# A change to a kernel

A Trainium2 kernel in raw Bass. Each change is traced through the code before it is run; then its result is given, and at the end why.

## The inputs

From the reference program:

~~~python
kernel_name = 'mk_flamingo_gated_d1_seqx_r8_277a4f'
~~~

The reference program's inputs, by name, type and shape:

~~~text
x: float32 [8, 256, 256]
ctx_2048: float32 [8, 64, 256]
g_xattn: float32 [1]
g_ffn: float32 [1]
L0_xattn_ln_w: float32 [256]
L0_xattn_ln_b: float32 [256]
L0_xattn_wq: float32 [2048, 256]
L0_xattn_wq_scale: float32 []
L0_xattn_q_in_scale: float32 [256]
L0_xattn_wqx: float32 [2048, 256]
L0_xattn_wqx_scale: float32 []
L0_xattn_qx_in_scale: float32 [256]
L0_xattn_wk: float32 [1024, 256]
L0_xattn_wk_scale: float32 []
L0_xattn_k_in_scale: float32 [256]
L0_xattn_wv: float32 [1024, 256]
L0_xattn_wv_scale: float32 []
L0_xattn_v_in_scale: float32 [256]
L0_xattn_w_kv_x: float32 [2048, 256]
L0_xattn_qln_w: float32 [128]
L0_xattn_qln_b: float32 [128]
L0_xattn_kln_w: float32 [128]
L0_xattn_kln_b: float32 [128]
L0_xattn_qxln_w: float32 [128]
L0_xattn_qxln_b: float32 [128]
L0_xattn_kxln_w: float32 [128]
L0_xattn_kxln_b: float32 [128]
L0_xattn_wproj: float32 [256, 4096]
L0_xattn_proj_w_scale: float32 []
L0_xattn_proj_in_scale: float32 []
L0_xattn_proj_smooth: float32 [4096]
L0_ffn_gate_w: float32 [8, 256]
L0_ffn_w1: float32 [8, 256, 176]
L0_ffn_w3: float32 [8, 256, 176]
L0_ffn_w2: float32 [8, 176, 256]
L0_ffn_sw1: float32 [256, 352]
L0_ffn_sw3: float32 [256, 352]
L0_ffn_sw2: float32 [352, 256]
~~~

## The kernel

This version passes the check below. Parts that the changes do not touch are left out, as marked.

~~~python
from contextlib import ExitStack
import concourse.bass as bass
from concourse import mybir
F32 = mybir.dt.float32
F16 = mybir.dt.float16
BF16 = mybir.dt.bfloat16
U16 = mybir.dt.uint16
ALU = mybir.AluOpType
ACT = mybir.ActivationFunctionType
AX = mybir.AxisListType
P = 128
B, S, SC, H = 8, 256, 64, 256
G, HPG, D = 8, 2, 128
NH = G * HPG
HC = H // P
ST = S // P
E, I, SHARED = 8, 176, 352
IT = E * I + SHARED
FC = -(-IT // P)
FLAST = IT - (FC - 1) * P
EC = E * I // P
STEPS = B * G
LAGS = 5
# ... lines 24 to 27 left out
FSTEPS = NBLK * FC
FLAG = 2
EPS = 1e-5
SMSCALE = D ** -0.5
WSCALE = 256.0
Q8 = 1.0 / 256.0
# ... lines 34 to 44 stand in the diff
NVEC = C_SM + 2 * NH
S_WQ, S_WQX, S_WK, S_WV, S_PIN, S_PW, S_GX, S_GF = range(8)
def build(nc, x, wallT, wpT, w1T, w3T, w2s, gateT, ctxT, vecs, scal, ident, expert_rows, out):
    ctx = ExitStack()
    with ctx:
        def sb(name, shape, dt):
            return ctx.enter_context(nc.sbuf_tensor(name, shape, dt))
        def sem(name):
# ... lines 53 to 62 stand in the diff
        qmap = sb("qmap", [P, 4], F32)
        rins = sb("rins", [P, 8], F32)
        rsm = sb("rsm", [P, 2 * NH], F32)
        wsrow = sb("wsrow", [P, NU], F32)
# ... lines 67 to 73 stand in the diff
        erev = sb("erev", [P, NT, E], F32)
        hold_cell = sb("hold_cell", [P, HOLDS], F32)
        xs = sb("xs", [P, (B + 1) * ST, H], F32)
        ctx_hi = sb("ctx_hi", [P, HC, (B + 1) * SC], F16)
        ctx_lo = sb("ctx_lo", [P, HC, (B + 1) * SC], F16)
        cx_hi = sb("cx_hi", [P, HC, SC], F16)
        cx_lo = sb("cx_lo", [P, HC, SC], F16)
# ... lines 81 to 95 left out
        sq = sb("sq", [P, 2, NU, D], F32)
        ss = sb("ss", [P, 2, NU], F32)
# ... lines 98 to 106 left out
        pT = sb("pT", [P, 2, 3, HPG * S], F32)
        v = sb("v", [P, G, ST, D], F32)
        vx = sb("vx", [P, G, D], F32)
# ... lines 110 to 118 stand in the diff
        w1_lo, w3_lo, w2_lo = (flo[:, k * WF:(k + 1) * WF] for k in range(3))
        sel = fhi[0:2 * E, 3 * WF:3 * WF + EC * P]
        fstage = [sq[:, :, :, :].rearrange("p a u d -> p (a u d)"), raw[:, :, :, :].rearrange("p a u d -> p (a u d)")]
# ... lines 122 to 138 left out
        ld_vec, ld_x0, ld_x, ld_ctx, ld_rows, ld_wp = (sem("ld_" + n) for n in ("vec", "x0", "x", "ctx", "rows", "wp"))
        ld_w = [sem("ld_w0"), sem("ld_w1")]
        ld_ffn = [sem("ld_ffn0"), sem("ld_ffn1")]
        exps_set, tanh_done, consts = sem("exps_set"), sem("tanh_done"), sem("consts")
        w_summed, w_scaled, w_centred, w_hi_done, w_lo_done = (sem("w_" + n) for n in (
            "summed", "scaled", "centred", "hi_done", "lo_done"))
        ctx_hi_done = sem("ctx_hi_done")
        fr_st, fr_var, fr_rs, fr_z1, fr_z2, fr_T, fr_ln, fr_y, fr_q, fr_xq = (sem("fr_" + n) for n in (
            "st", "var", "rs", "z1", "z2", "T", "ln", "y", "q", "xq"))
        ta_st, ta_var, ta_rs, ta_z, ta_T, ta_hi, ta_lo = (sem("ta_" + n) for n in ("st", "var", "rs", "z", "T", "hi", "lo"))
        mm_q0, mm_q1, mm_kv, mm_x, mm_qT, mm_qxT, mm_kT, mm_s0, mm_s1, mm_sx, mm_p0, mm_p1, mm_px, mm_core, mm_xo, \
            mm_out = (sem("mm_" + n) for n in "q0 q1 kv x qT qxT kT s0 s1 sx p0 p1 px core xo out".split())
        a_q0, a_q1, a_kv, a_x, a_kT, a_e0, a_e1, a_ex, a_core, a_xo = (
            sem("a_" + n) for n in "q0 q1 kv x kT e0 e1 ex core xo".split())
        d_ss, d_var, d_qT, d_qxT, d_m0, d_m1, d_mx, d_rl, d_p0, d_p1, d_px, d_clip, d_rnd, d_cq, d_x1 = (
            sem("d_" + n) for n in "ss var qT qxT m0 m1 mx rl p0 p1 px clip rnd cq x1".split())
        g_rstd, g_u, g_norm = sem("g_rstd"), sem("g_u"), sem("g_norm")
        f_whi, f_wlo, f_lgm, f_lg, f_rt, f_ex, f_cwm, f_cw, f_cwT, f_cwTs, f_h, f_g, f_bc, f_silu, f_a, f_b, f_ahi, \
            f_alo, f_y, f_out, f_stored = (sem("f_" + n) for n in (
                "whi wlo lgm lg rt ex cwm cw cwT cwTs h g bc silu a b ahi alo y out stored").split())
        def done(eng, s, step):
            if isinstance(step, int) and step < 0:
                return
            eng.wait_ge(s, step + 1)
        def live(step, steps=STEPS):
            return not isinstance(step, int) or 0 <= step < steps
        def tile(buf, i):
# ... lines 166 to 173 stand in the diff
            kind, k = ffn_pieces[i]
            if kind != "w2":
                return [(P, 0, IT, k * FC * P)]
            n = W2H if k == 0 else FC - 1 - W2H
            return [(P, 0, n * H, k * W2H * H)] + ([(FLAST, n * H, H, (FC - 1) * H)] if k else [])
        block = ctx.enter_context(nc.Block())
        @block.sync
        def _(sp):
            xt = x.rearrange("(t p) h -> p t h", p=P)
            sp.dma_start(xs[:, 0:ST, :], xt[:, 0:ST, :]).then_inc(ld_x0, 16)
# ... lines 184 to 198 stand in the diff
                if i < 2:
                    sp.wait_ge(d_ss if i == 0 else mm_kT, STEPS)
                else:
                    sp.wait_ge(f_wlo, i - 1)
                dst, lsem = fstage[i % 2], ld_ffn[i % 2]
                if kind == "w2":
# ... lines 205 to 207 left out
                    if k == 1:
                        sp.dma_start(dst[0:FLAST, n * H:(n + 1) * H], w2s[(FC - 1) * P:IT, :]).then_inc(lsem, 16)
                else:
                    srcw = w1T if kind == "w1" else w3T
                    sp.dma_start(dst[:, 0:IT], srcw[k * P:(k + 1) * P, :]).then_inc(lsem, 16)
            ot = out.rearrange("(t p) h -> p t h", p=P)
            with sp.Fori(0, NBLK) as blk:
                done(sp, f_out, blk)
                sp.dma_start(ot[:, bass.ds(blk * BT, BT), :], yout).then_inc(f_stored, 16)
            sp.wait_ge(f_stored, 16 * NBLK)
        @block.tensor
        def _(pe):
            def split3(o, lh, ll, rh, rl_, start=True, stop=True):
                nc.tensor.matmul(o, lh, rh, start=start, stop=False)
                nc.tensor.matmul(o, lh, rl_, start=False, stop=False)
                return nc.tensor.matmul(o, ll, rh, start=False, stop=stop)
            def proj(o, kind, rows, col, n):
                for c in range(HC):
                    l = xq[:, kind, c, rows]
                    nc.tensor.matmul(o, l, w_hi[:, c, col:col + n], start=(c == 0), stop=False)
                    last = nc.tensor.matmul(o, l, w_lo[:, c, col:col + n], start=False, stop=(c == HC - 1))
                return last
            def transpose_tokens(src, s):
                for c in range(HC):
                    for t in range(ST):
                        last = nc.tensor.transpose(T1[:, c * S + t * P:c * S + (t + 1) * P], src[:, t, c * P:(c + 1) * P],
                                                   idt[:, :])
# ... lines 235 to 247 stand in the diff
                        done(pe, a_kT, n); done(pe, d_qT, n)
                        done(pe, a_ex, n - 1)
                    else:
                        done(pe, a_e1, n - 1)
                    for t in range(ST):
                        last = nc.tensor.matmul(o[:, t * S:(t + 1) * S], qT[:, p, 0, h, t * P:(t + 1) * P], kT[:, p, 0:S],
                                                start=True, stop=True)
                    last.then_inc(s, 1)
                def scores_cross(n, p):
                    done(pe, d_qxT, n)
                    done(pe, a_e0, n)
# ... lines 259 to 264 stand in the diff
                def project_q(n, t):
                    o, s = (A0, mm_q0) if t == 0 else (A1, mm_q1)
# ... lines 267 to 294 stand in the diff
                    if k == 0:
# ... lines 296 to 302 stand in the diff
                    for h in range(HPG):
                        for t in range(ST):
                            last = nc.tensor.transpose(o[:, h * S + t * P:h * S + (t + 1) * P],
                                                       raw[:, p, UQ + t * 2 * HPG + k * HPG + h, :], idt[:, :])
                    last.then_inc(s, 1)
                def transpose_k(n, p):
# ... lines 309 to 311 left out
                    nc.tensor.transpose(T1[:, S:KT], raw[0:SC, p, UKX, :], idt[0:SC, 0:SC]).then_inc(mm_kT, 1)
                def transpose_p(n, p, k):
# ... lines 314 to 318 left out
                            done(pe, d_qxT, n + 1)
                    else:
# ... lines 321 to 331 stand in the diff
                def pv_core(n, p, vg):
                    done(pe, d_p0, n); done(pe, d_p1, n)
# ... lines 334 to 337 left out
                def pv_cross(n, p, vg):
                    done(pe, d_px, n)
                    done(pe, a_core, n)
                    nc.tensor.matmul(VB[:, :], vx[0:SC, vg, :], pT[0:SC, p, 2, :], start=True, stop=True).then_inc(mm_xo, 1)
                def project_out(n, p, og):
# ... lines 343 to 345 left out
                    for j in range(2 * HPG):
                        for t in range(ST):
                            row = (j // HPG) * NH + og * HPG + j % HPG
                            last = nc.tensor.matmul(JB[:, t * H:(t + 1) * H], cq[:, p, j, t * P:(t + 1) * P], wp[:, row, :],
                                                    start=(og == 0 and j == 0 and t == 0),
                                                    stop=(og == G - 1 and j == 2 * HPG - 1), skip_group_check=True)
                    last.then_inc(mm_out, 1)
                if live(n0 - 2): scores_self(n0 - 2, par(2), 0)
                if live(n0): project_q(n0, 0)
                if live(n0 - 2): scores_self(n0 - 2, par(2), 1)
# ... lines 356 to 362 stand in the diff
                if live(n0 - 1): transpose_q(n0 - 1, par(1), 0)
                if live(n0): project_kv(n0)
                if live(n0 - 1): transpose_q(n0 - 1, par(1), 1)
                if live(n0 - 4): pv_cross(n0 - 4, par(4), (g - 4) % G)
# ... lines 367 to 373 stand in the diff
                    if live(n0 - 1):
                        done(pe, a_kT, n0 - 1)
                    done(pe, fr_z2, b + 1)
                    transpose_tokens(z, fr_T)
                if g == TAIL_G and live(n0) and live(b - 1, B):
# ... lines 379 to 402 left out
            def ffn_tick(blk, j):
# ... lines 404 to 413 left out
                def down(m, j):
# ... lines 415 to 418 left out
                    for t in range(BT):
                        o = (JB, T1)[t // 2][:, (t % 2) * H:(t % 2 + 1) * H]
                        r = slice(t * P, (t + 1) * P)
                        wh, wl = w2_hi[0:n, j * H:(j + 1) * H], w2_lo[0:n, j * H:(j + 1) * H]
# ... lines 423 to 429 left out
                if live(m, FSTEPS):
                    done(pe, f_silu, m - 2)
                    up((A0, A1)[j % 2], w1_hi, w1_lo).then_inc(f_h, 1)
                    done(pe, f_a, m - 2)
                    up((S0, S1)[j % 2], w3_hi, w3_lo, weights_next=j < EC and not routing).then_inc(f_g, 1)
# ... lines 435 to 460 left out
        def _(act):
            def front_ln(fb):
                done(act, fr_T, fb)
                for c in range(HC):
                    last = nc.scalar.activation(lnT[:, c, :], T1[:, c * S:(c + 1) * S], ACT.Identity,
                                                bias=vec[:, C_LNB + c:C_LNB + c + 1], scale=vec[:, C_LNW + c:C_LNW + c + 1])
                last.then_inc(fr_ln, 1)
            def tail_high(tb):
# ... lines 469 to 483 stand in the diff
                for rows, c0, n, d0 in ffn_parts(i):
                    last = nc.scalar.activation(dst[0:rows, d0:d0 + n], fstage[i % 2][0:rows, c0:c0 + n], ACT.Copy, scale=WSCALE)
                last.then_inc(f_whi, 1)
            def tick(b, g):
                n0 = b * G + g
                def par(lag):
                    return (g - lag) % 2
                def read_q(n, p, t):
# ... lines 492 to 499 left out
                    nc.scalar.activation(raw[:, p, u, :], ov, ACT.Copy).then_inc(r, 1)
                def read_kv(n, p):
# ... lines 502 to 506 left out
                    nc.scalar.activation(v[:, g, :, :], ov[:, :, 1, :], ACT.Copy, scale=scl[:, S_WV:S_WV + 1]).then_inc(a_kv, 1)
                def read_x(n, p):
# ... lines 509 to 512 left out
                    nc.scalar.activation(vx[0:SC, g, :], A1[0:SC, D:2 * D], ACT.Copy, scale=1.0 / WSCALE).then_inc(a_x, 1)
                def key_maps(n, p):
                    done(act, mm_kT, n)
                    done(act, mm_sx, n - 2)
                    for k, w in ((slice(0, S), C_KW), (slice(S, KT), C_KXW)):
                        last = nc.scalar.activation(kT[:, p, k], T1[:, k], ACT.Identity, bias=vec[:, w + 1:w + 2],
                                                    scale=vec[:, w:w + 1])
# ... lines 520 to 537 left out
                def scale_out(n, p, k, og):
# ... lines 539 to 542 left out
                    for h in range(HPG):
                        col = k * NH + og * HPG + h
                        last = nc.scalar.activation(yb[:, p, k * HPG + h, :], VB[:, h * S:(h + 1) * S], ACT.Copy,
                                                    scale=rsm[:, col:col + 1])
                    last.then_inc(r, 1)
                if live(n0 - 2): exp_self(n0 - 2, par(2), 0)
                if live(n0): read_q(n0, par(0), 0)
                if live(n0 - 2): exp_self(n0 - 2, par(2), 1)
                if live(n0): read_q(n0, par(0), 1)
                if live(n0 - 2): exp_cross(n0 - 2, par(2))
                if live(n0 - 4): scale_out(n0 - 4, par(4), 0, (g - 4) % G)
                if live(n0): read_kv(n0, par(0))
# ... lines 555 to 562 stand in the diff
                    tail_high(b - 1)
# ... lines 564 to 571 stand in the diff
            act.wait_ge(ld_x, 16)
            for g in range(G):
                tick(0, g)
            with act.Fori(1, B) as b:
                for g in range(G):
# ... lines 577 to 585 left out
            def ffn_tick(blk, j):
                m = blk * FC + j
                n = P if j < FC - 1 else FLAST
                def high(m, j):
# ... lines 590 to 592 left out
                    nc.scalar.activation(a_hi[0:n, j % 3, :], act_b[0:n, j % 2, :], ACT.Copy).then_inc(f_ahi, 1)
                if live(m, FSTEPS):
# ... lines 595 to 598 left out
                    if isinstance(m, int) and m == 1:
                        for q in range(NBLK):
                            done(act, f_cwT, q)
                            nc.scalar.activation(cwT[:, q * TB:(q + 1) * TB], T0[0:2 * E, :], ACT.Copy).then_inc(f_cwTs, 1)
# ... lines 603 to 611 left out
        def _(dve):
            held = [0]
            def hold():
                held[0] = (held[0] + 1) % HOLDS
                nc.vector.memset(hold_cell[:, held[0]:held[0] + 1], 0.0)
            def statistics(first, bst, mv, ve, seen, s, svar):
# ... lines 618 to 626 left out
                nc.vector.tensor_scalar(ve[:, :], mv[:, :, 1], EPS, None, ALU.add).then_inc(svar, 1)
            def front1(fb):
                statistics(lambda t: tile(xs, fb * ST + t), bst, mv, ve, fb * 4, fr_st, fr_var)
            def front2(fb):
                dve.wait_ge(fr_rs, fb * 2 + 1)
                done(dve, fr_y, fb - 1)
                for t in range(ST):
# ... lines 634 to 639 stand in the diff
                dve.wait_ge(fr_rs, fb * 2 + 2)
# ... lines 641 to 668 stand in the diff
                last.then_inc(ta_z, 1)
            def tail_low(tb):
# ... lines 671 to 693 stand in the diff
                kind = ffn_pieces[i][0]
                hi, lo = {"w1": (w1_hi, w1_lo), "w3": (w3_hi, w3_lo), "w2": (w2_hi, w2_lo)}[kind]
                for rows, c0, n, d0 in ffn_parts(i):
# ... lines 697 to 702 stand in the diff
                    return (g - lag) % 2
                def maxima(n, p, k):
                    o, s, r, j, w = ((S0, mm_s0, d_m0, 0, S), (S1, mm_s1, d_m1, ST, S), (S0, mm_sx, d_mx, 4, SC))[k]
                    rows = HPG * ST if k == 2 else ST
# ... lines 707 to 717 left out
                def read_q(n, p, k):
                    o, s, r = (T1, mm_qT, d_qT) if k == 0 else (T0, mm_qxT, d_qxT)
                    done(dve, s, n)
# ... lines 721 to 730 stand in the diff
                def sums(n, p):
# ... lines 732 to 734 left out
                def round_out(n, p):
# ... lines 736 to 738 left out
                    bits = cq[:, p, :, :].bitcast(U16)
# ... lines 740 to 778 stand in the diff
            nc.vector.memset(raw[:, :, UKX, :], 0.0)
            nc.vector.memset(sq[:, :, UKX, :], 0.0)
            nc.vector.memset(xs[:, B * ST:, :], 0.0)
# ... lines 782 to 787 stand in the diff
            seen = [0]
# ... lines 789 to 796 left out
            own(nc.vector.memset(wsrow[:, UKX:UKX + 1], 1.0 / WSCALE))
            front3(0)
            own(nc.vector.tensor_tensor(wsrow[:, :], wsrow[:, :], wsrow[:, :], ALU.mult))
            nc.vector.reciprocal(rins[:, :], vec[:, C_INS:C_INS + 8])
            nc.vector.reciprocal(rsm[:, :], vec[:, C_SM:C_SM + 2 * NH])
            own(nc.vector.reciprocal(epsw[:, :], wsrow[:, :]))
# ... lines 803 to 808 stand in the diff
            nc.vector.tensor_scalar(gates[:, 2:3], gates[:, 0:1], scl[:, S_PIN:S_PIN + 1], scl[:, S_PW:S_PW + 1],
# ... lines 810 to 823 stand in the diff
            with dve.Fori(1, B) as b:
                for g in range(G):
                    tick(b, g)
# ... lines 827 to 832 stand in the diff
                ffn_low(i)
            tail2(B - 1)
            tail_low(B - 1)
# ... lines 836 to 856 left out
            nc.vector.tensor_tensor(rm[:, 3, :], rm[:, 1, :], rm[:, 0, :], ALU.subtract).then_inc(f_rt, 1)
# ... lines 858 to 862 left out
            own2(nc.vector.tensor_tensor(rt[:, 4, :, :], rt[:, 2, :, :], wide(rm[:, 5, :]), ALU.mult))
            own2(nc.vector.tensor_copy(cwh, rt[:, 4, :, :]))
            nc.vector.tensor_copy(cw2[:, :, 0:E], cwh)
            nc.vector.tensor_tensor(cw2[:, :, E:2 * E], rt[:, 4, :, :], cwh, ALU.subtract).then_inc(f_cw, 1)
            def ffn_tick(blk, j):
                m = blk * FC + j
# ... lines 869 to 876 stand in the diff
                                                              ALU.mult, ALU.add)
                    last.then_inc(f_out, 1)
                if live(m, FSTEPS):
# ... lines 880 to 884 left out
                    nc.vector.scalar_tensor_tensor(dst[0:n, j % 2, :], up, 1.0 / WSCALE, act_s[0:n, j % 2, :], ALU.mult,
                                                   ALU.mult).then_inc(f_a, 1)
                    done(dve, f_a, m)
                    if j < EC:
                        dve.wait_ge(f_bc, blk * EC + j + 1)
                        nc.vector.tensor_tensor(act_b[0:n, j % 2, :], act_a[0:n, j % 2, :], VB[0:n, :], ALU.mult
                                                ).then_inc(f_b, 1)
                    else:
                        held[0] = (held[0] + 1) % HOLDS
# ... lines 894 to 899 stand in the diff
                for j in range(FC):
                    ffn_tick(blk, j)
# ... lines 902 to 904 left out
        def _(pool):
            def rsqrt(dst, src, n):
                return nc.gpsimd.tensor_tensor(dst, src, mhalf[:, 0:n], ALU.pow)
            def front(fb, k):
                pool.wait_ge(fr_var, fb * 2 + k + 1)
                rsqrt(rs[:, :], ve[:, :], ST).then_inc(fr_rs, 1)
# ... lines 911 to 921 stand in the diff
                    return (g - lag) % 2
                def normalise_p(n, p):
                    done(pool, d_rl, n)
                    for buf, c0, w in ((prob, 0, S), (probx, 4, SC)):
                        last = nc.gpsimd.tensor_tensor(
                            buf[:, p, :, :], buf[:, p, :, :],
                            rl[:, p, c0:c0 + 4].rearrange("p (j o) -> p j o", o=1).to_broadcast([P, 4, w]), ALU.mult)
                    last.then_inc(g_norm, 1)
                def normalise_u(n, p):
                    done(pool, d_var, n)
                    rsqrt(rstd[:, p, :], var[:, p, :], NU).then_inc(g_rstd, 1)
                    done(pool, g_rstd, n)
# ... lines 934 to 953 stand in the diff
                for g in range(G):
                    tick(b, g)
            for g in range(2):
                tick(B, g)
            tail(B - 1)
            def ffn_tick(blk, j):
# ... lines 960 to 969 left out
def kernel(**inputs):
# ... lines 971 to 974 left out
    a = {k: np.asarray(v) for k, v in inputs.items()}
    att = lambda n: a["L0_xattn_" + n]
# ... lines 977 to 985 stand in the diff
        rows[E + e, e * I:(e + 1) * I] = 1.0
    vecs = np.concatenate([pc(att(n)) for n in (
        "ln_w", "ln_b", "q_in_scale", "qx_in_scale", "k_in_scale", "v_in_scale", "qln_w", "qln_b", "kln_w", "kln_b",
        "qxln_w", "qxln_b", "kxln_w", "kxln_b", "proj_smooth")], axis=1)
    scal = np.concatenate([v.reshape(1) for v in (
# ... lines 991 to 997 stand in the diff
        "gateT": ffn("gate_w").T, "ctxT": a["ctx_2048"].reshape(B * SC, H).T, "vecs": vecs, "scal": scal,
        "ident": np.eye(P, dtype=np.float32), "expert_rows": rows,
    }
    arrays = {k: np.ascontiguousarray(v) for k, v in arrays.items()}
# ... lines 1002 to 1007 left out
~~~

## The check

Each version is built for the chip and then run in the instruction-level simulator with its race detector on. The run must end, and the outputs must be finite and agree with the reference within bounds. A version can fail by a data race, a semaphore race, a deadlock, NaN or inf, wrong values, a read of memory that it has not written, or a refusal by the build. The simulator fills memory that was never written with NaN and refuses most reads of bytes that still belong to an earlier tile.

## Change 1, to the kernel above

~~~diff
--- before.py
+++ after.py
@@ -34,11 +34,10 @@
 FP8MAX = 448.0 * Q8
 RNE7 = 1.5 * 2.0 ** 30
 HOLDS = 3
-FRONT_G = 5
-TAIL_G = 7
-GB = 2
-NB = G // GB
-WQ, WQX, WK, WV, WKX, WVX, WB = 0, 512, 1024, 1280, 1536, 1792, 2048
+FRONT_G = 3
+TAIL_G = 6
+WQ, WQX, WK, WKX, WVX, WV, WB = 0, 256, 512, 640, 768, 896, 1024
+NORM = 6
 UQ, UK, UKX, NU = 0, ST * 2 * HPG, ST * 2 * HPG + ST, ST * 2 * HPG + ST + 1
 KT = S + SC
 C_LNW, C_LNB, C_INS, C_QW, C_KW, C_QXW, C_KXW, C_SM = 0, 2, 4, 12, 14, 16, 18, 20
@@ -53,10 +52,10 @@
             return ctx.enter_context(nc.semaphore(name))
         A0, A1, T0, T1, S0, S1, VB, JB = (ctx.enter_context(nc.psum_tensor(n, [P, 512], F32))
                                           for n in ("A0", "A1", "T0", "T1", "S0", "S1", "VB", "JB"))
-        w_hi = sb("w_hi", [P, HC, NB * WB], F16)
-        w_lo = sb("w_lo", [P, HC, NB * WB], F16)
+        w_hi = sb("w_hi", [P, HC, G * WB], F16)
+        w_lo = sb("w_lo", [P, HC, G * WB], F16)
         wp = sb("wp", [P, 2 * NH, H], F16)
-        stage = sb("stage", [P, 2, WB], F32)
+        stage = sb("stage", [P, 2, HC, WB], F32)
         vec = sb("vec", [P, NVEC], F32)
         scl = sb("scl", [P, 8], F32)
         idt = sb("idt", [P, P], F32)
@@ -67,7 +66,8 @@
         epsw = sb("epsw", [P, NU], F32)
         mhalf = sb("mhalf", [P, 16], F32)
         gates = sb("gates", [P, 4], F32)
-        msum = sb("msum", [P, 12], F32)
+        msum = sb("msum", [P, HC, NORM], F32)
+        smean = sb("smean", [P, HC, NORM], F32)
         gate_f = sb("gate_f", [P, HC, E], F32)
         gate_hi = sb("gate_hi", [P, HC, E], F16)
         gate_lo = sb("gate_lo", [P, HC, E], F16)
@@ -110,9 +110,10 @@
         yb = sb("yb", [P, 2, 2 * HPG, S], BF16)
         cq = yb[:, :, :, :].bitcast(F16)
         ctx_f = prob[:, 0, :, :].rearrange("p a s -> p (a s)").rearrange("p (c n) -> p c n", c=HC)
-        zT_hi, zT_lo = (stage[:, k, :].bitcast(F16).rearrange("p (c n) -> p c n", c=HC) for k in range(2))
+        zT_hi, zT_lo = (stage[:, k, :, :].rearrange("p c n -> p (c n)").bitcast(F16).rearrange("p (c n) -> p c n", c=HC)
+                        for k in range(2))
         WF = HC * FC * P
-        assert 3 * WF + EC * P <= HC * NB * WB
+        assert 3 * WF + EC * P <= HC * G * WB
         fhi = w_hi[:, :, :].rearrange("p c n -> p (c n)")
         flo = w_lo[:, :, :].rearrange("p c n -> p (c n)")
         w1_hi, w3_hi, w2_hi = (fhi[:, k * WF:(k + 1) * WF] for k in range(3))
@@ -166,8 +167,7 @@
             return buf[:, i, :] if isinstance(i, int) else buf[:, bass.ds(i, 1), :].rearrange("p a h -> p (a h)")
         def cols(buf, start, n):
             return buf[:, :, start:start + n] if isinstance(start, int) else buf[:, :, bass.ds(start, n)]
-        pieces = [(k, c) for k in range(NB) for c in range(HC)]
-        prep_at = {g: g + HC for g in range(len(pieces) - HC)}
+        prep_at = {0: (1, 2)} | {g: (g + 2,) for g in range(1, G - 2)}
         ffn_pieces = [("w1", 0), ("w1", 1), ("w3", 0), ("w3", 1), ("w2", 0), ("w2", 1)]
         W2H = FC // 2
         def ffn_parts(i):
@@ -184,15 +184,15 @@
             sp.dma_start(vec[:, :], vecs).then_inc(ld_vec, 16)
             sp.dma_start(scl[:, :], scal.to_broadcast([P, 8])).then_inc(ld_vec, 16)
             sp.dma_start(idt[:, :], ident).then_inc(ld_vec, 16)
-            for i, (k, c) in enumerate(pieces):
-                if i == HC:
+            for k in range(G):
+                if k == 2:
                     sp.dma_start(ctx_f, ctxT.rearrange("(c p) n -> p c n", p=P)).then_inc(ld_ctx, 16)
                     sp.dma_start(gate_f[:, :, :], gateT.rearrange("(c p) e -> p c e", p=P)).then_inc(ld_ctx, 16)
-                if i >= 2:
-                    sp.wait_ge(w_lo_done, i - 1)
-                sp.dma_start(stage[:, i % 2, :], wallT[c * P:(c + 1) * P, k * WB:(k + 1) * WB]).then_inc(ld_w[i % 2], 16)
-                if i == HC:
                     sp.dma_start(xs[:, ST:B * ST, :], xt[:, ST:B * ST, :]).then_inc(ld_x, 16)
+                if k >= 2:
+                    sp.wait_ge(w_lo_done, k - 1)
+                sp.dma_start(stage[:, k % 2, :, :], wallT[:, k * WB:(k + 1) * WB].rearrange("(c p) n -> p c n", p=P)
+                             ).then_inc(ld_w[k % 2], 16)
             sp.wait_ge(mm_x, STEPS)
             sp.dma_start(sel, expert_rows).then_inc(ld_rows, 16)
             for i, (kind, k) in enumerate(ffn_pieces):
@@ -235,13 +235,9 @@
                 last.then_inc(s, 1)
             def tick(b, g):
                 n0 = b * G + g
-                wcol = (g // GB) * WB
-                gg = g % GB
+                wcol = g * WB
                 def par(lag):
                     return (g - lag) % 2
-                def t1_free():
-                    done(pe, fr_ln, b + 1 if g > FRONT_G else b)
-                    done(pe, ta_lo, b - 2)
                 def scores_self(n, p, h):
                     o, s = (S0, mm_s0) if h == 0 else (S1, mm_s1)
                     if h == 0:
@@ -259,6 +255,8 @@
                     for h in range(HPG):
                         for t in range(ST):
                             k = h * ST + t
+                            if k == HPG * ST - 1:
+                                done(pe, d_p0, n - 1)
                             last = nc.tensor.matmul(S0[:, k * SC:(k + 1) * SC], qT[:, p, 1, h, t * P:(t + 1) * P],
                                                     kT[:, p, S:KT], start=True, stop=True)
                     last.then_inc(mm_sx, 1)
@@ -267,28 +265,27 @@
                     if t == 0:
                         done(pe, fr_xq, b)
                         if isinstance(b, int):
-                            pe.wait_ge(w_lo_done, HC * (g // GB + 1))
+                            pe.wait_ge(w_lo_done, g + 1)
                         done(pe, a_kv, n - 1)
                     else:
                         done(pe, a_x, n - 1)
                     r = slice(t * P, (t + 1) * P)
                     for k, w in enumerate((WQ, WQX)):
-                        last = proj(o[:, k * HPG * D:(k + 1) * HPG * D], k, r, wcol + w + gg * HPG * D, HPG * D)
+                        last = proj(o[:, k * HPG * D:(k + 1) * HPG * D], k, r, wcol + w, HPG * D)
                     last.then_inc(s, 1)
                 def project_kv(n):
                     done(pe, a_q0, n)
                     for t in range(ST):
                         r = slice(t * P, (t + 1) * P)
                         for k, w in enumerate((WK, WV)):
-                            last = proj(A0[:, (t * 2 + k) * D:(t * 2 + k + 1) * D], 2 + k, r, wcol + w + gg * D, D)
+                            last = proj(A0[:, (t * 2 + k) * D:(t * 2 + k + 1) * D], 2 + k, r, wcol + w, D)
                     last.then_inc(mm_kv, 1)
                 def project_x(n):
                     done(pe, a_q1, n)
-                    o = A1[0:SC, 0:2 * D].rearrange("p (k d) -> p k d", d=D)
                     for c in range(HC):
-                        wh, wl = (w[:, c, wcol + WKX:wcol + WB].rearrange("p (k q d) -> p q k d", k=2, d=D)[:, gg, :, :]
-                                  for w in (w_hi, w_lo))
-                        last = split3(o, cx_hi[:, c, :], cx_lo[:, c, :], wh, wl, start=(c == 0), stop=(c == HC - 1))
+                        wh, wl = (w[:, c, wcol + WKX:wcol + WV] for w in (w_hi, w_lo))
+                        last = split3(A1[0:SC, 0:2 * D], cx_hi[:, c, :], cx_lo[:, c, :], wh, wl, start=(c == 0),
+                                      stop=(c == HC - 1))
                     last.then_inc(mm_x, 1)
                 def transpose_q(n, p, k):
                     o, s = (T1, mm_qT) if k == 0 else (T0, mm_qxT)
@@ -296,7 +293,6 @@
                         done(pe, g_u, n)
                         done(pe, d_p1, n - 2)
                         done(pe, a_kT, n - 1)
-                        t1_free()
                     else:
                         done(pe, d_px, n - 2)
                         done(pe, d_qxT, n - 1)
@@ -321,11 +317,16 @@
                         done(pe, d_p1, n - 1)
                         if live(n + 1):
                             done(pe, a_kT, n + 1)
-                        t1_free()
+                            if g == FRONT_G + 1:
+                                done(pe, fr_ln, b + 1)
+                            if g == TAIL_G + 1:
+                                done(pe, ta_lo, b - 1)
                     for j in range(HPG * ST):
                         last = nc.tensor.transpose(o[:, j * P:(j + 1) * P], prob[:, p, j, k * P:(k + 1) * P], idt[:, :])
                     last.then_inc(s, 1)
                 def transpose_px(n, p):
+                    if not live(n + 1):
+                        done(pe, d_p0, n)
                     for j in range(HPG * ST):
                         last = nc.tensor.transpose(T0[0:SC, j * P:(j + 1) * P], probx[:, p, j, :], idt[:, :])
                     last.then_inc(mm_px, 1)
@@ -356,7 +357,6 @@
                 if live(n0 - 3): transpose_p(n0 - 3, par(3), 0)
                 if live(n0): project_q(n0, 1)
                 if live(n0 - 3): transpose_p(n0 - 3, par(3), 1)
-                if live(n0 - 3): done(pe, d_p0, n0 - 3)
                 if live(n0 - 2): scores_cross(n0 - 2, par(2))
                 if live(n0 - 3): transpose_px(n0 - 3, par(3))
                 if live(n0 - 4): pv_core(n0 - 4, par(4), (g - 4) % G)
@@ -367,7 +367,7 @@
                 if live(n0 - 1): transpose_k(n0 - 1, par(1))
                 if live(n0): project_x(n0)
                 if live(n0 - LAGS):
-                    if b is not None and n0 is not None and isinstance(n0, int) and n0 == LAGS:
+                    if isinstance(n0, int) and n0 == LAGS:
                         pe.wait_ge(ld_wp, 16)
                     project_out(n0 - LAGS, par(LAGS), (g - LAGS) % G)
                 if g == FRONT_G and live(n0):
@@ -469,15 +469,15 @@
                 done(act, ta_T, tb)
                 nc.scalar.activation(cols(zT_hi, tb * S, S), T1[:, :].rearrange("p (c s) -> p c s", c=HC), ACT.Copy
                                      ).then_inc(ta_hi, 1)
-            def prepare(i):
-                k, c = pieces[i]
-                act.wait_ge(ld_w[i % 2], 16 * (i // 2 + 1))
-                st_ = stage[:, i % 2, :]
-                nc.scalar.activation(st_[:, WV:WKX], st_[:, WV:WKX], ACT.Copy, scale=vec[:, C_INS + 6 + c:C_INS + 7 + c])
-                nc.scalar.activation(st_[:, WVX:WB], st_[:, WVX:WB], ACT.Copy, scale=WSCALE).then_inc(w_scaled, 1)
-                act.wait_ge(w_scaled, i + 1)
-                act.wait_ge(w_centred, i + 1)
-                nc.scalar.activation(w_hi[:, c, k * WB:(k + 1) * WB], st_, ACT.Copy).then_inc(w_hi_done, 1)
+            def prepare(k):
+                act.wait_ge(ld_w[k % 2], 16 * (k // 2 + 1))
+                st_ = stage[:, k % 2, :, :]
+                for c in range(HC):
+                    nc.scalar.activation(st_[:, c, WV:WB], st_[:, c, WV:WB], ACT.Copy, scale=vec[:, C_INS + 6 + c:C_INS + 7 + c])
+                nc.scalar.activation(st_[:, :, WVX:WV], st_[:, :, WVX:WV], ACT.Copy, scale=WSCALE).then_inc(w_scaled, 1)
+                act.wait_ge(w_scaled, k + 1)
+                act.wait_ge(w_centred, k + 1)
+                nc.scalar.activation(w_hi[:, :, k * WB:(k + 1) * WB], st_, ACT.Copy).then_inc(w_hi_done, 1)
             def ffn_high(i):
                 act.wait_ge(ld_ffn[i % 2], 16 * (i // 2 + 1) + (16 if i == len(ffn_pieces) - 1 else 0))
                 dst = {"w1": w1_hi, "w3": w3_hi, "w2": w2_hi}[ffn_pieces[i][0]]
@@ -555,8 +555,9 @@
                 if live(n0 - 4): scale_out(n0 - 4, par(4), 1, (g - 4) % G)
                 if live(n0 - 1): key_maps(n0 - 1, par(1))
                 if live(n0): read_x(n0, par(0))
-                if isinstance(b, int) and b == 0 and g in prep_at:
-                    prepare(prep_at[g])
+                if isinstance(b, int) and b == 0:
+                    for k in prep_at.get(g, ()):
+                        prepare(k)
                 if g == FRONT_G and live(n0):
                     front_ln(b + 1)
                 if g == TAIL_G and live(n0) and live(b - 1, B):
@@ -564,8 +565,7 @@
             act.wait_ge(ld_vec, 48)
             nc.scalar.activation(gates[:, 0:2], scl[:, S_GX:S_GF + 1], ACT.Tanh).then_inc(tanh_done, 1)
             front_ln(0)
-            for i in range(HC):
-                prepare(i)
+            prepare(0)
             act.wait_ge(ld_ctx, 32)
             nc.scalar.activation(ctx_hi[:, :, 0:B * SC], ctx_f, ACT.Copy)
             nc.scalar.activation(gate_hi[:, :, :], gate_f[:, :, :], ACT.Copy, scale=WSCALE).then_inc(ctx_hi_done, 1)
@@ -634,6 +634,7 @@
                     last = nc.vector.tensor_scalar(z[:, t, :], tile(xs, fb * ST + t), mv[:, t, 0:1], rs[:, t:t + 1],
                                                    ALU.subtract, ALU.mult)
                 last.then_inc(fr_z1, 1)
+            def front2_stats(fb):
                 done(dve, fr_z1, fb)
                 statistics(lambda t: z[:, t, :], bst, mv, ve, fb * 4 + 2, fr_st, fr_var)
             def front3(fb):
@@ -641,28 +642,32 @@
                 for t in range(ST):
                     last = nc.vector.tensor_scalar(z[:, t, :], z[:, t, :], mv[:, t, 0:1], rs[:, t:t + 1], ALU.subtract, ALU.mult)
                 last.then_inc(fr_z2, 1)
-            def front4(fb):
-                done(dve, fr_ln, fb)
-                for k in range(4):
+            def front_scale(fb, kinds):
+                if kinds[0] == 0:
+                    done(dve, fr_ln, fb)
+                for k in kinds:
                     for c in range(HC):
                         last = nc.vector.tensor_scalar(yq[:, k, c, :], lnT[:, c, :], rins[:, k * 2 + c:k * 2 + c + 1], None,
                                                        ALU.mult)
-                last.then_inc(fr_y, 1)
+                if kinds[-1] == 3:
+                    last.then_inc(fr_y, 1)
+            def front_clip(fb):
                 done(dve, fr_y, fb)
                 nc.vector.tensor_scalar(zq[:, :, :, :], yq[:, :, :, :], FP8MAX, -FP8MAX, ALU.min, ALU.max).then_inc(fr_q, 1)
+            def front_round(fb):
                 dve.wait_ge(fr_q, fb * 2 + 1)
                 bits = zq[:, :, :, :].bitcast(U16)
                 nc.vector.tensor_scalar(bits, bits, RNE7, RNE7, ALU.add, ALU.subtract).then_inc(fr_q, 1)
-            def front5(fb):
+            def front_xq(fb):
                 dve.wait_ge(fr_q, fb * 2 + 2)
                 nc.vector.tensor_scalar(xq[:, :, :, :], zq[:, :, :, :], 1.0 / Q8, None, ALU.mult)
+            def front_cx(fb):
                 nc.vector.tensor_copy(cx_hi[:, :, :], cols(ctx_hi, fb * SC, SC))
                 nc.vector.tensor_copy(cx_lo[:, :, :], cols(ctx_lo, fb * SC, SC)).then_inc(fr_xq, 1)
             def tail1(tb):
                 statistics(lambda t: tile(xs, tb * ST + t), bst2, mv2, ve2, tb * 2, ta_st, ta_var)
             def tail2(tb):
                 done(dve, ta_rs, tb)
-                done(dve, ta_T, tb - 1)
                 for t in range(ST):
                     last = nc.vector.tensor_scalar(zf[:, t, :], tile(xs, tb * ST + t), mv2[:, t, 0:1], rs2[:, t:t + 1],
                                                    ALU.subtract, ALU.mult)
@@ -671,23 +676,23 @@
                 done(dve, ta_hi, tb)
                 nc.vector.tensor_tensor(cols(zT_lo, tb * S, S), T1[:, :].rearrange("p (c s) -> p c s", c=HC),
                                         cols(zT_hi, tb * S, S), ALU.subtract).then_inc(ta_lo, 1)
-            def prepare(i):
-                k, c = pieces[i]
-                dve.wait_ge(ld_w[i % 2], 16 * (i // 2 + 1))
-                st_ = stage[:, i % 2, :]
-                segs = [(w, w // D, n, vec[:, C_INS + 2 * q + c:C_INS + 2 * q + c + 1])
-                        for q, (w, n) in enumerate(((WQ, 4), (WQX, 4), (WK, 2)))] + [(WKX, 10, 2, WSCALE)]
-                heads = lambda w, n: st_[:, w:w + n * D].rearrange("p (h d) -> p h d", d=D)
-                nc.vector.tensor_reduce(msum[:, 0:10], heads(0, 10), AX.X, ALU.add)
-                nc.vector.tensor_reduce(msum[:, 10:12], heads(WKX, 2), AX.X, ALU.add).then_inc(w_summed, 1)
-                dve.wait_ge(w_summed, 2 * i + 1)
-                for w, m0, n, s in segs:
-                    last = nc.vector.tensor_scalar(msum[:, m0:m0 + n], msum[:, m0:m0 + n], s, -1.0 / D, ALU.mult, ALU.mult)
+            def prepare(k):
+                done(dve, w_centred, k - 1)
+                dve.wait_ge(ld_w[k % 2], 16 * (k // 2 + 1))
+                st_ = stage[:, k % 2, :, :]
+                for c in range(HC):
+                    last = nc.vector.tensor_reduce(msum[:, c, :], st_[:, c, 0:NORM * D].rearrange("p (h d) -> p h d", d=D),
+                                                   AX.X, ALU.add)
                 last.then_inc(w_summed, 1)
-                dve.wait_ge(w_summed, 2 * i + 2)
-                for w, m0, n, s in segs:
-                    mean = msum[:, m0:m0 + n].rearrange("p (h o) -> p h o", o=1).to_broadcast([P, n, D])
-                    last = nc.vector.scalar_tensor_tensor(heads(w, n), heads(w, n), s, mean, ALU.mult, ALU.add)
+                dve.wait_ge(w_summed, 2 * k + 1)
+                nc.vector.tensor_tensor(msum[:, :, :], msum[:, :, :], smean[:, :, :], ALU.mult).then_inc(w_summed, 1)
+                dve.wait_ge(w_summed, 2 * k + 2)
+                for c in range(HC):
+                    for q, (w, m0, n) in enumerate(((WQ, 0, HPG), (WQX, HPG, HPG), (WK, 2 * HPG, 1), (WKX, 2 * HPG + 1, 1))):
+                        hd = st_[:, c, w:w + n * D].rearrange("p (h d) -> p h d", d=D)
+                        mean = msum[:, c, m0:m0 + n].rearrange("p (h o) -> p h o", o=1).to_broadcast([P, n, D])
+                        scale = WSCALE if w == WKX else vec[:, C_INS + 2 * q + c:C_INS + 2 * q + c + 1]
+                        last = nc.vector.scalar_tensor_tensor(hd, hd, scale, mean, ALU.mult, ALU.add)
                 last.then_inc(w_centred, 1)
             def ffn_low(i):
                 done(dve, f_whi, i)
@@ -697,6 +702,12 @@
                     last = nc.vector.scalar_tensor_tensor(lo[0:rows, d0:d0 + n], fstage[i % 2][0:rows, c0:c0 + n], WSCALE,
                                                           hi[0:rows, d0:d0 + n], ALU.mult, ALU.subtract)
                 last.then_inc(f_wlo, 1)
+            def residual(ob):
+                done(dve, mm_out, ob * G + G - 1)
+                for t in range(ST):
+                    xv = tile(xs, ob * ST + t)
+                    last = nc.vector.scalar_tensor_tensor(xv, JB[:, t * H:(t + 1) * H], gates[:, 2:3], xv, ALU.mult, ALU.add)
+                last.then_inc(d_x1, 1)
             def tick(b, g):
                 n0 = b * G + g
                 def par(lag):
@@ -721,10 +732,13 @@
                     done(dve, mm_s1 if k == 0 else mm_sx, n - 2)
                     nc.vector.tensor_scalar(qT[:, p, k, :, :].rearrange("p h s -> p (h s)"), o[:, :], qmap[:, 2 * k:2 * k + 1],
                                             qmap[:, 2 * k + 1:2 * k + 2], ALU.mult, ALU.add).then_inc(r, 1)
+                def variances_q(n, p):
+                    done(dve, a_q1, n)
+                    done(dve, g_u, n - 2)
+                    nc.vector.tensor_reduce(ss[:, p, 0:UK], sq[:, p, 0:UK, :], AX.X, ALU.add)
                 def variances(n, p):
                     done(dve, a_x, n)
-                    done(dve, g_u, n - 2)
-                    nc.vector.tensor_reduce(ss[:, p, :], sq[:, p, :, :], AX.X, ALU.add).then_inc(d_ss, 1)
+                    nc.vector.tensor_reduce(ss[:, p, UK:NU], sq[:, p, UK:NU, :], AX.X, ALU.add).then_inc(d_ss, 1)
                     done(dve, d_ss, n)
                     nc.vector.scalar_tensor_tensor(var[:, p, :], ss[:, p, :], 1.0 / D, epsw[:, :], ALU.mult, ALU.add
                                                    ).then_inc(d_var, 1)
@@ -740,39 +754,45 @@
                     nc.vector.tensor_scalar(bits, bits, RNE7, RNE7, ALU.add, ALU.subtract).then_inc(d_rnd, 1)
                     done(dve, d_rnd, n)
                     nc.vector.tensor_scalar(cq[:, p, :, :], cq[:, p, :, :], 1.0 / Q8, None, ALU.mult).then_inc(d_cq, 1)
-                def residual(ob):
-                    done(dve, mm_out, ob * G + G - 1)
-                    for t in range(ST):
-                        xv = tile(xs, ob * ST + t)
-                        last = nc.vector.scalar_tensor_tensor(xv, JB[:, t * H:(t + 1) * H], gates[:, 2:3], xv, ALU.mult, ALU.add)
-                    last.then_inc(d_x1, 1)
+                between = live(n0)
+                tail = live(n0) and live(b - 1, B)
+                preps = prep_at.get(g, ()) if isinstance(b, int) and b == 0 else ()
                 if live(n0 - 2): maxima(n0 - 2, par(2), 0)
                 if live(n0 - 2): maxima(n0 - 2, par(2), 1)
+                if tail and g == TAIL_G + 1: tail_low(b - 1)
                 if live(n0 - 3): read_p(n0 - 3, par(3), 0)
                 if live(n0 - 3): read_p(n0 - 3, par(3), 1)
                 if live(n0 - 2): maxima(n0 - 2, par(2), 2)
                 if live(n0 - 3): read_p(n0 - 3, par(3), 2)
+                if between:
+                    if g == 0: front1(b + 1)
+                    if g == 1: front2(b + 1)
+                    if g == 2: front2_stats(b + 1)
+                    if g == FRONT_G: front3(b + 1)
+                    if g == FRONT_G + 1: front_scale(b + 1, (0, 1))
+                    if g == TAIL_G: front_clip(b + 1)
+                if g == LAGS and live(n0 - LAGS) and live(b - 1, B): residual(b - 1)
+                if tail and g == TAIL_G: tail2(b - 1)
+                for k in preps[:1]:
+                    prepare(k)
                 if live(n0 - 1): read_q(n0 - 1, par(1), 0)
                 if live(n0 - 2): sums(n0 - 2, par(2))
                 if live(n0 - 1): read_q(n0 - 1, par(1), 1)
+                if live(n0): variances_q(n0, par(0))
+                if between:
+                    if g == FRONT_G + 1: front_scale(b + 1, (2, 3))
+                    if g == TAIL_G: front_round(b + 1)
+                    if g == G - 1:
+                        done(dve, mm_kv, n0)
+                        front_xq(b + 1)
+                if tail and g == LAGS: tail1(b - 1)
                 if live(n0 - 4): round_out(n0 - 4, par(4))
-                if isinstance(b, int) and b == 0 and g in prep_at:
-                    prepare(prep_at[g])
                 if live(n0): variances(n0, par(0))
-                if (g - LAGS) % G == G - 1 and live(n0 - LAGS):
-                    residual(b - 1)
-                if live(n0):
-                    if g == 2: front1(b + 1)
-                    if g == 3: front2(b + 1)
-                    if g == 4: front3(b + 1)
-                    if g == 5 and live(b - 1, B): tail1(b - 1)
-                    if g == 6:
-                        front4(b + 1)
-                        if live(b - 1, B): tail2(b - 1)
-                    if g == 7:
-                        done(dve, mm_x, n0)
-                        front5(b + 1)
-                        if live(b - 1, B): tail_low(b - 1)
+                for k in preps[1:]:
+                    prepare(k)
+                if between and g == G - 1:
+                    done(dve, mm_x, n0)
+                    front_cx(b + 1)
             nc.vector.memset(mhalf[:, :], -0.5).then_inc(exps_set, 1)
             dve.wait_ge(ld_x0, 16)
             front1(0)
@@ -782,6 +802,7 @@
             nc.vector.memset(ctx_hi[:, :, B * SC:], 0.0)
             nc.vector.memset(ctx_lo[:, :, B * SC:], 0.0)
             front2(0)
+            front2_stats(0)
             for e in range(E):
                 nc.vector.memset(erev[:, :, e], float(E - e))
             dve.wait_ge(ld_vec, 48)
@@ -803,6 +824,11 @@
             nc.vector.tensor_scalar(epsw[:, :], epsw[:, :], EPS, None, ALU.mult)
             nc.vector.tensor_scalar(rins[:, :], rins[:, :], Q8, None, ALU.mult)
             nc.vector.tensor_scalar(rsm[:, :], rsm[:, :], Q8, None, ALU.mult)
+            for c in range(HC):
+                for q, (m0, n) in enumerate(((0, HPG), (HPG, HPG), (2 * HPG, 1))):
+                    nc.vector.tensor_scalar(smean[:, c, m0:m0 + n], vec[:, C_INS + 2 * q + c:C_INS + 2 * q + c + 1].to_broadcast([P, n]),
+                                            -1.0 / D, None, ALU.mult)
+                nc.vector.memset(smean[:, c, NORM - 1:NORM], -WSCALE / D)
             for k, c in enumerate((C_QW, C_QXW)):
                 nc.vector.tensor_scalar(qmap[:, 2 * k:2 * k + 2], vec[:, c:c + 2], SMSCALE, None, ALU.mult)
             dve.wait_ge(tanh_done, 1)
@@ -810,14 +836,16 @@
                                     ALU.mult, ALU.mult)
             own(nc.vector.tensor_scalar(gates[:, 3:4], gates[:, 1:2], 1.0 / WSCALE, None, ALU.mult))
             prepare(0)
-            front4(0)
-            prepare(1)
+            front_scale(0, range(4))
+            front_clip(0)
+            front_round(0)
             dve.wait_ge(ctx_hi_done, 1)
             own(nc.vector.tensor_tensor(ctx_lo[:, :, 0:B * SC], ctx_f, ctx_hi[:, :, 0:B * SC], ALU.subtract))
             nc.vector.scalar_tensor_tensor(gate_lo[:, :, :].rearrange("p c e -> p (c e)"),
                                            gate_f[:, :, :].rearrange("p c e -> p (c e)"), WSCALE,
                                            gate_hi[:, :, :].rearrange("p c e -> p (c e)"), ALU.mult, ALU.subtract)
-            front5(0)
+            front_xq(0)
+            front_cx(0)
             dve.wait_ge(ld_x, 16)
             for g in range(G):
                 tick(0, g)
@@ -827,6 +855,7 @@
             for g in range(LAGS):
                 tick(B, g)
                 ffn_low(g)
+            residual(B - 1)
             dve.wait_ge(d_x1, B)
             tail1(B - 1)
             for i in range(LAGS, len(ffn_pieces)):
@@ -869,8 +898,6 @@
                 n = P if j < FC - 1 else FLAST
                 def finish(ob):
                     done(dve, f_y, ob * FC + FC - 1)
-                    if not isinstance(ob, int) or ob > 0:
-                        dve.wait_ge(f_stored, 16 * ob)
                     for t in range(BT):
                         o = (JB, T1)[t // 2][:, (t % 2) * H:(t % 2 + 1) * H]
                         last = nc.vector.scalar_tensor_tensor(yout[:, t, :], o, gates[:, 3:4], tile(xs, ob * BT + t),
@@ -894,6 +921,8 @@
                         nc.vector.memset(hold_cell[:, held[0]:held[0] + 1], 0.0).then_inc(f_b, 1)
                 if j == FLAG - 1 and live(m - FLAG, FSTEPS):
                     finish(blk - 1)
+                if j == FC - 1 and not isinstance(blk, int):
+                    dve.wait_ge(f_stored, 16 * blk)
             for j in range(FC):
                 ffn_tick(0, j)
             with dve.Fori(1, NBLK) as blk:
@@ -911,11 +940,10 @@
             def tail(tb):
                 done(pool, ta_var, tb)
                 rsqrt(rs2[:, :], ve2[:, :], ST).then_inc(ta_rs, 1)
-            def prepare(i):
-                k, c = pieces[i]
-                pool.wait_ge(w_hi_done, i + 1)
-                blk = slice(k * WB, (k + 1) * WB)
-                nc.gpsimd.tensor_tensor(w_lo[:, c, blk], stage[:, i % 2, :], w_hi[:, c, blk], ALU.subtract).then_inc(w_lo_done, 1)
+            def prepare(k):
+                pool.wait_ge(w_hi_done, k + 1)
+                w = slice(k * WB, (k + 1) * WB)
+                nc.gpsimd.tensor_tensor(w_lo[:, :, w], stage[:, k % 2, :, :], w_hi[:, :, w], ALU.subtract).then_inc(w_lo_done, 1)
             def tick(b, g):
                 n0 = b * G + g
                 def par(lag):
@@ -934,20 +962,22 @@
                     nc.gpsimd.tensor_tensor(raw[:, p, :, :], raw[:, p, :, :],
                                             rstd[:, p, :].rearrange("p (u o) -> p u o", o=1).to_broadcast([P, NU, D]),
                                             ALU.mult).then_inc(g_u, 1)
+                preps = prep_at.get(g, ()) if isinstance(b, int) and b == 0 else ()
                 if live(n0 - 2): normalise_p(n0 - 2, par(2))
-                if isinstance(b, int) and b == 0 and g in prep_at:
-                    prepare(prep_at[g])
+                if live(n0):
+                    if g == 0: front(b + 1, 0)
+                    if g == 2: front(b + 1, 1)
+                    if g == LAGS and live(b - 1, B): tail(b - 1)
+                for k in preps[:-1]:
+                    prepare(k)
                 if live(n0): normalise_u(n0, par(0))
-                if live(n0):
-                    if g == 2: front(b + 1, 0)
-                    if g == 3: front(b + 1, 1)
-                    if g == 5 and live(b - 1, B): tail(b - 1)
+                for k in preps[-1:]:
+                    prepare(k)
             pool.dma_start(wp[:, :, :], wpT.rearrange("(t p) o -> p t o", p=P)).then_inc(ld_wp, 16)
             pool.wait_ge(exps_set, 1)
             front(0, 0)
             front(0, 1)
-            for i in range(HC):
-                prepare(i)
+            prepare(0)
             for g in range(G):
                 tick(0, g)
             with pool.Fori(1, B) as b:
@@ -977,9 +1007,9 @@
     ffn = lambda n: a["L0_ffn_" + n]
     pc = lambda v: np.ascontiguousarray(v.reshape(-1, P).T)
     flat = lambda w: w.transpose(1, 0, 2).reshape(H, -1)
-    blocks = lambda w: w.T.reshape(H, NB, -1)
+    blocks = lambda w: w.T.reshape(H, G, -1)
     kvx = att("w_kv_x")
-    wall = np.concatenate([blocks(w) for w in (att("wq"), att("wqx"), att("wk"), att("wv"), kvx[:G * D], kvx[G * D:])], axis=2)
+    wall = np.concatenate([blocks(w) for w in (att("wq"), att("wqx"), att("wk"), kvx[:G * D], kvx[G * D:], att("wv"))], axis=2)
     rows = np.zeros((2 * E, EC * P), np.float16)
     for e in range(E):
         rows[e, e * I:(e + 1) * I] = 1.0
@@ -991,7 +1021,7 @@
         att("wq_scale"), att("wqx_scale"), att("wk_scale"), att("wv_scale"), att("proj_in_scale"), att("proj_w_scale"),
         a["g_xattn"], a["g_ffn"])]).reshape(1, 8)
     arrays = {
-        "x": a["x"].reshape(B * S, H), "wallT": wall.reshape(H, NB * WB), "wpT": att("wproj").T,
+        "x": a["x"].reshape(B * S, H), "wallT": wall.reshape(H, G * WB), "wpT": att("wproj").T,
         "w1T": np.concatenate([flat(ffn("w1")), ffn("sw1")], axis=1),
         "w3T": np.concatenate([flat(ffn("w3")), ffn("sw3")], axis=1),
         "w2s": np.concatenate([ffn("w2").reshape(E * I, H), ffn("sw2")], axis=0),
~~~

### Trace

1. Hunks, in the diff's order:
- Constants: FRONT_G 5 to 3, TAIL_G 7 to 6; `WQ..WB` become a per-head-group layout, NORM = 6.
- `w_hi/w_lo`, `stage` reshaped; `msum` reshaped; `smean` new; zT views follow `stage`.
- `prep_at`: two pieces at g 0, then one each at g 1 to 5. SP loads whole pieces, `ld_x` earlier.
- PE: `t1_free` replaced by waits at g 4 and 7; the `d_p0` wait moves; weight slices change.
- ACT, DVE, Pool `prepare(k)`; front and tail work split and moved.
- `residual` moves from g 4 to g 5; `tail2` loses its `ta_T` wait; `variances` split in two.
- `finish` loses its `f_stored` wait, which moves to j == FC-1.
- Host: `wall` in the new column order.

2. Layout. Each piece has wq 256, wqx 256, wk 128, kvx K 128, kvx V 128, wv 128, which is 1024 = WB. The constants 0, 256, 512, 640, 768, 896 match that concatenation. `project_x` takes `WKX:WV`, 640 to 896: 256 columns for `A1[0:SC, 0:256]`. NORM*D = 768 covers 2+2+1+1 heads. `w_hi` was 4*2048 columns per c and is 8*1024. `stage` was 4096 words and is 2*2*1024. WF = 2*14*128 = 3584; 10752+1408 = 12160 ≤ 16384. The layout is consistent.

3. Does `smean` have a writer before use? It is written in the DVE prelude for columns 0:2, 2:4, 4:5 and 5, then `own(... gates[:, 3:4] ...)` follows, before `prepare(0)`. `own` is partly left out. The following reduce and `dve.wait_ge(w_summed, 2 * k + 1)` also wait on a later DVE completion, ahead of the multiply that reads it. Values: sum*scale*(-1/D), and -WSCALE/D for KX. This closes.

4. Weight pipeline, b = 0. `prep_at` is {0:(1,2), 1:(3), ..., 5:(7)}. SP k=2 waits `w_lo_done` ≥ 1, from the prelude. Tick 0 on DVE: prepare(1), variances(0), prepare(2). ACT: read_x(0), then prepare(1), prepare(2). Pool: prepare(1), normalise_u(0), prepare(2). Load 3 needs `w_lo_done` ≥ 2, Pool's tick 0; DVE asks for it in tick 1. Load 4 needs 3, the end of Pool tick 0, and DVE asks in tick 2. Load 7 needs 6, Pool's prepare(5) in tick 3, and DVE asks in tick 5. PE at g needs g+1: g=7 needs 8, Pool tick 5. No cycle. ACT scales 768:1024 while DVE centres 0:768, disjoint; the full copy waits for both `w_scaled` and `w_centred`. `msum` reuse waits `done(dve, w_centred, k - 1)`.

5. Could `zT_hi` in `stage` overwrite pieces still read? Its first write is b=1, g=6. PE's g=7 wait for `w_lo_done` 8 precedes the matmuls whose results ACT reads, so Pool's reads are over.

6. Front chain. g=0 front1(b+1) gives `fr_var`, and Pool front(...,0) at g=0. At g=1 front2 waits `fr_rs` 2fb+1 and `fr_y` fb-1. At g=2 front2_stats waits `fr_z1`, and Pool front(...,1) follows. At g=3 front3 waits `fr_rs` 2fb+2, and PE transposes after `fr_z2`. At g=4 front_scale waits `fr_ln`, at g=6 clip waits `fr_y`, and round waits `fr_q`. At g=7 front_xq waits `mm_kv` n0 and front_cx waits `mm_x` n0. `xq` has no reader after kv in that block, and `fr_xq` is raised last, after both writes. PE reaches project_kv without needing DVE work placed after front_xq. It closes.

7. T1 without `t1_free`. Front transposes end tick 3; the next T1 writer is `transpose_p(n0-3, ., 1)` in tick 4, which has `if g == FRONT_G + 1: done(pe, fr_ln, b + 1)`. At b=0, n=1, live. Tail transposes end tick 6; the next writer in tick 7 has `done(pe, ta_lo, b - 1)`, skipped at b=0 where there is no tail. Does tick 7 lock? DVE does maxima 0 and 1 before tail_low, PE issued both scores before that transpose, and ACT's tail_high ends tick 6. No cycle. In ticks of b=B both earlier waits have already passed.

8. `tail2` without `ta_T`: `zf` for tb is written after DVE's tail_low(tb-1), which waited `ta_hi`, raised by ACT after `done(act, ta_T, tb)`. The removed wait was implied.

9. T0 and `d_p0`. The last matmul of scores_cross(n0-2) waits `d_p0` n0-3, the old value, before transpose_px on T0. When scores_cross is not live, n0 = 66, `if not live(n + 1)` supplies the wait. Closed.

10. `variances_q` waits `a_q1` and `g_u` n-2 and writes `ss[0:UK]` with no increment. `d_ss` is raised by the later reduce on the same engine; the Trainium skill's VectorE page has the next op start after the pipe empties, so the wait on `d_ss` covers both.

11. `residual(b-1)` in tick 5 waits `mm_out` 8(b-1)+8, PE's tick 4. PE's next JB write ends tick 5; its wait lines are left out. Does `tail1(b-1)`, same tick, read `xs` too early? No printed wait on `d_x1` stands between them in the loop, and variances' own `d_ss` wait now comes after tail1. Between them run read_q twice, the left-out sums body and variances_q, the last a reduce over 8*128 elements. The Trainium skill's VectorE page says a same-engine read-after-write without a wait can be stale, yet that one intervening DVE op removes it. Three printed ops intervene, so stale data does not follow; how strictly the detector treats it remains the residue. After the loops `dve.wait_ge(d_x1, B)` covers B-1.

12. `yout`. finish(blk-1) runs at j=1 of blk. The block before waits at j=13 for 16*(blk-1), which is store blk-2 complete. blk=1 needs none, as finish(0) is the first write; blk=2 is covered by blk=1's wait of 16; the last finish by 16*(NBLK-1). Each store waited for is issued after an f_out already raised, so no lock.

13. Weighing. Columns, counts and T1 guards agree. The riskiest new access is tail1's read of `xs` after residual in one tick, closed only by the intervening Vector ops, not by a semaphore. If a fault exists, a race there comes first; the forecast is a pass.

Verdict before the run: it passes the check (chance of passing: 77 in 100).

### Result

The version failed with a data race.

~~~text
RaceCondition: Single-core race (core 0)
READ(xs) without proper synchronization with prior op WRITE(xs) which is DVE instruction #382, but this READ is only synchronized with DVE instructions through #381.
Prior Instruction I-4669 : DVE TensorScalarPtr out=[dt.float32@xs_set:R[DVE_tmp_4667][[4608, 128], [1, 256]]] in=[dt.float32@JB_set:[[512, 128], [1, 256]], dt.float32@gates_set+2:[[4, 128], [1, 1]], dt.float32@xs_set:R[DVE_tmp_4667][[4608, 128], [1, 256]]] op0=AluOpType.mult reverse0=False op1=AluOpType.add reverse1=False apply_transpose=False is_tensor_scalar_addr=False is_scalar_tensor_tensor=True is_tensor_tensor_scan=False negate_second_output=False 
Current Instruction I-4693 : DVE BNStats out=[dt.float32@bst2_set:[[12, 128], [1, 6]]] in=[dt.float32@xs_set:R[DVE_tmp_4667][[4608, 128], [1, 256]]] 
~~~

## Trying a fix

Step 11 found this pair: I-4669, DVE #382, is `residual`'s write of `xs`; I-4693 is `tail1`'s BNStats read, synchronized only through #381. Intervening Vector ops are no wait. `tail1` needs `d_x1` at count b first; the loop lacks it, the epilogue has it.

~~~diff
--- before.py
+++ after.py
@@ -786,5 +786,7 @@
                         done(dve, mm_kv, n0)
                         front_xq(b + 1)
-                if tail and g == LAGS: tail1(b - 1)
+                if tail and g == LAGS:
+                    done(dve, d_x1, b - 1)
+                    tail1(b - 1)
                 if live(n0 - 4): round_out(n0 - 4, par(4))
                 if live(n0): variances(n0, par(0))
~~~

`residual(b - 1)` raises `d_x1` to b on its last write, earlier in the same DVE tick, so the new wait asks for exactly that count and covers both token tiles. It waits only on work already issued, so it adds no cycle. `tail2` reads `xs` later and is covered too. The remaining risk is a second race hidden by this one, in the moved T1 or `yout` waits; the traced guards make that less likely. Chance of passing: 86 in 100.

The patched version passed the check.

The run confirms that the one `done(dve, d_x1, b - 1)` before `tail1(b - 1)` satisfies the check; the patched version was not run on a chip. The patch cures the fault and keeps every moved part of the change. It gives up only letting `tail1` start before `residual` has completed. Moving `tail1` behind `variances`, whose `d_ss` wait also covers `residual`, is another place; no run tested it.

## Why change 1 failed

The rule comes from the message: the checker wants a wait on a Vector completion or an explicit drain even between two ops of one engine, where the first writes bytes that the second reads. Before the change, `residual` ran at g 4 and `tail1` at g 5, after that tick's `done(dve, d_ss, n)`, which covered the write.

By the Trainium skill's VectorE page, one intervening Vector op removed the stale read measured on trn2, though in other access shapes. The failing version on a chip: not run.

The trace in hindsight. Step 11 found the exact pair and noted "No printed wait on `d_x1` stands between them in the loop". It then closed the question with the skill page's measurement about intervening ops, and left the detector as a "residue". Step 13 ranked that place first and still forecast a pass. The assumption was that ops which make the chip safe also satisfy the race detector.

The printed code argued against that. `front_clip` waits `done(dve, fr_y, fb)` two ticks after `front_scale`, and the epilogue has `dve.wait_ge(d_x1, B)` directly before `tail1(B - 1)`, in the kernel above even with `ffn_low(4)` between the residual and that wait. Step 11 also saw that the `d_ss` wait of `variances` had come to stand after `tail1`, without asking what it had ordered before.

Step 10 leans on the pipe emptying, which the VectorE page says is no data-visibility fence. Its finding stands because the `d_ss` wait covers a completion later on the same in-order engine.

To carry over. When a change moves a Vector write, its Vector reader or a wait that stood between them, look between the two for a wait that covers a Vector completion at or after that write, directly or through another engine that waited for it. Intervening Vector ops may protect trn2 by the VectorE page, but this message shows that the race detector does not count them.
